# A change to a kernel

A Trainium2 kernel in raw Bass. Each change is traced through the code before it is run; then its result is given, and at the end why.

## The inputs

From the reference program:

~~~python
kernel_name = 'mk_xattn_ffn_d2_seqx_r8_8b9961'
~~~

The reference program's inputs, by name, type and shape:

~~~text
x: float32 [32, 64, 512]
ctx_4096: float32 [32, 64, 512]
mask_1x1xSxS2_ff0: float32 [1, 1, 64, 64]
L0_xattn_Wq_w: float32 [512, 512]
L0_xattn_Wq_b: float32 [512]
L0_xattn_Wk_w: float32 [512, 512]
L0_xattn_Wk_b: float32 [512]
L0_xattn_fn_w: float32 [512]
L0_xattn_qn_w: float32 [512]
L0_xattn_kn_w: float32 [512]
L0_ffn_c1_w: float32 [16, 512]
L0_ffn_c2_w: float32 [1792, 16]
L0_ffn_w1: float32 [1792, 512]
L0_ffn_w2t: float32 [1792, 512]
L1_xattn_Wq: float32 [4096, 512]
L1_xattn_Wk: float32 [1024, 512]
L1_xattn_Wv: float32 [1024, 512]
L1_xattn_Wo: float32 [512, 4096]
L1_xattn_q_norm_w: float32 [128]
L1_xattn_k_norm_w: float32 [128]
L1_ffn_weight: float32 [512, 512]
L1_ffn_bias: float32 [512]
L1_ffn_centroids: float32 [64, 512]
L1_ffn_assignments: int32 [512]
~~~

## The kernel

This version passes the check below. Parts that the changes do not touch are left out, as marked.

~~~python
from contextlib import ExitStack
import numpy as np
import concourse.bass as bass
from concourse import mybir
F32 = mybir.dt.float32
F32R = mybir.dt.float32r
BF16 = mybir.dt.bfloat16
I32 = mybir.dt.int32
ALU = mybir.AluOpType
ACT = mybir.ActivationFunctionType
AX = mybir.AxisListType
P = 128
D = 512
KD = D // P
ROWS = 2048
S = 64
CHUNK = 512
TPC = CHUNK // P
NCH = ROWS // CHUNK
# ... lines 20 to 22 left out
QC = 448
# ... lines 24 to 28 left out
H = 32
KVH = 8
HD = 128
G = H // KVH
# ... lines 33 to 37 left out
def split_mm(pe, out, a_hi, a_lo, b_hi, b_lo, first, last):
    pe.matmul(out, a_hi, b_hi, start=first, stop=False)
    pe.matmul(out, a_lo, b_hi, start=False, stop=False)
    return pe.matmul(out, a_hi, b_lo, start=False, stop=last)
class Prep:
    def __init__(self, nc, ctx, mem):
        self.m = mem
        sem = lambda n: ctx.enter_context(nc.semaphore(n))
        self.var = sem("ln_var_steps")
        self.rstd, self.norm, self.ps = sem("ln_rstd"), sem("ln_norm"), sem("xT_ps")
        self.hi, self.lo = sem("xT_hi_done"), sem("xT_lo_done")
    def dve_stats(self, dve, p, cn):
        m = self.m
        for t in range(TPC):
            ins = dve.bn_stats(m.ln_st[:, t, :], m.x[:, bass.ts(cn * TPC + t, D)])
        ins.then_inc(self.var, 1)
        dve.wait_ge(self.var, 3 * p + 1)
        dve.memset(m.ln_ve[:, :], LN_EPS)
        for t in range(TPC):
            ins = dve.bn_aggr(m.ln_mv[:, t, :], m.ln_st[:, t, :])
        ins.then_inc(self.var, 1)
        dve.wait_ge(self.var, 3 * p + 2)
        dve.tensor_scalar(m.ln_ve[:, :], m.ln_mv[:, :, 1], LN_EPS, None, ALU.add).then_inc(self.var, 1)
    def pool_rstd(self, pool, p):
        m = self.m
        pool.wait_ge(self.var, 3 * p + 3)
        pool.tensor_tensor(m.ln_rs[:, :], m.ln_ve[:, :], m.neg_half[:, 0:TPC], ALU.pow).then_inc(self.rstd, 1)
    def dve_norm(self, dve, p, cn):
        m = self.m
        dve.wait_ge(self.rstd, p + 1)
        for t in range(TPC):
# ... lines 69 to 92 stand in the diff
    m = Mem()
    sb = lambda n, s, d=F32: ctx.enter_context(nc.sbuf_tensor(n, s, d))
    m.x = sb("x_res", [P, NT * D])
    m.xT_hi, m.xT_lo = sb("xT_hi", [P, KD, CHUNK], F32R), sb("xT_lo", [P, KD, CHUNK], F32R)
# ... lines 97 to 99 left out
    m.neg_half = sb("neg_half", [P, TPC * G])
# ... lines 101 to 103 left out
    m.bank = [ctx.enter_context(nc.psum_tensor(f"bank{i}", [P, 512], F32)) for i in range(8)]
    return m
def stage_l0_attention(nc, m, prep, fw, a):
    with ExitStack() as ctx:
        sb = lambda n, s, d=F32: ctx.enter_context(nc.sbuf_tensor("a0_" + n, s, d))
        sem = lambda n: ctx.enter_context(nc.semaphore("a0_" + n))
        bq_bank, bk_bank, bxT, bcT, bqT, bkT, b_s, b_att = m.bank
# ... lines 111 to 118 left out
        fnw, wqk = sb("fnw", [P, D]), sb("wqk", [P, D])
# ... lines 120 to 123 left out
        xT_hi, cT_hi, qT_hi, kT_hi = (m.xT_hi[:, :, n * P:(n + 1) * P] for n in range(4))
        xT_lo, cT_lo, qT_lo, kT_lo = (m.xT_lo[:, :, n * P:(n + 1) * P] for n in range(4))
        qb, kb, kw, sq = sb("qb", [P, D]), sb("kb", [P, D]), sb("kw", [P, D]), sb("sq", [P, D])
        prob = sb("prob", [P, P])
# ... lines 128 to 131 left out
        qrs = sb("qrs", [P, 1])
# ... lines 133 to 140 left out
        s_xT, s_cT, s_xTh, s_cTh, s_cTl = sem("xT_ps"), sem("cT_ps"), sem("xT_hi_ok"), sem("cT_hi_ok"), sem("xcT_ok")
# ... lines 142 to 144 left out
        s_qT, s_kT, s_qTh, s_kTh, s_kTl = sem("qT_ps"), sem("kT_ps"), sem("qT_hi_ok"), sem("kT_hi_ok"), sem("qkT_ok")
        s_s, s_nmx, s_p, s_rden = sem("s_ps"), sem("scores_max_steps"), sem("prob_ok"), sem("rden_ok")
# ... lines 147 to 150 left out
        def run(body, tail=None):
            def go(eng):
                body(0, first=True)
                with eng.Fori(1, NT - 2) as n:
                    body(n)
                body(NT - 2, ahead=False)
                body(NT - 1, ahead=False, project=False)
                if tail:
                    tail(NT - 1)
            return go
# ... lines 161 to 179 left out
        def _(pool):
# ... lines 181 to 191 left out
            def normalise(n):
                pool.wait_ge(xc_in, (n + 1) * 32)
                pool.tensor_tensor(cw, craw[:, bass.ts(n % 2, D)], fnw[:, :], ALU.mult).then_inc(s_cw, 1)
# ... lines 195 to 198 left out
            def features_lo(n):
                pool.wait_ge(s_f, n + 1)
                pool.tensor_tensor(f_lo[:, bass.ts(n % RING, D)], f, f_hi[:, bass.ts(n % RING, D)],
                                   ALU.subtract).then_inc(s_fl, 1)
            def project_qk(n):
                pool.wait_ge(s_kb, n + 1)
                pool.tensor_tensor(kw[:, :], kb[:, :], wqk[:, :], ALU.mult).then_inc(s_kw, 1)
                pool.wait_ge(s_qkve, n + 1)
                pool.tensor_tensor(qkrs[:, :], qkve[:, :], m.neg_half[:, 0:2], ALU.pow).then_inc(s_qkrs, 1)
            def body(n, first=False, ahead=True, project=True):
                if ahead:
                    normalise(n + 2)
                if project:
                    project_qk(n + 1)
                if project and not ahead:
                    prep.pool_rstd(pool, 0)
                if ahead:
                    features_lo(n + 2)
                pool.wait_ge(w1h_ok, n + 1)
                pool.tensor_tensor(fw.w1_lo[:, bass.ts(n, QC)], w1_raw[:, :], fw.w1_hi[:, bass.ts(n, QC)],
                                   ALU.subtract).then_inc(w1l_ok, 1)
                if project and not ahead:
                    split_c1_c2()
# ... lines 222 to 226 left out
            def split_c1_c2():
                pool.wait_ge(ch_ok, 2)
                pool.tensor_tensor(fw.c1_lo[:, :, :], fw.c1_raw[:, :, :], fw.c1_hi[:, :, :], ALU.subtract).then_inc(cl_ok, 1)
                pool.wait_ge(cl_ok, 1)
                pool.tensor_tensor(fw.c2st[64:96, :], fw.c2_raw[64:96, :], fw.c2st[64:96, :], ALU.subtract).then_inc(cl_ok, 1)
# ... lines 232 to 234 left out
        def _(act):
# ... lines 236 to 240 left out
            act.dma_start(wqk[:, :], a.l0_knw.partition_broadcast(P)).then_inc(const_in, 16)
            act.dma_start(w1_raw[:, :], a.w1[:, 0:QC]).then_inc(w1_in, 16)
            def normalise(n):
# ... lines 244 to 248 left out
                act.activation(f_hi[:, bass.ts(n % RING, D)], cw, ACT.Copy, scale=crs[:, :]).then_inc(s_f, 1)
# ... lines 250 to 260 left out
            def scale_keys(n):
                act.wait_ge(s_kw, n + 1)
                act.wait_ge(s_qkrs, n + 1)
                act.activation(kn, kw[:, :], ACT.Copy, scale=qkrs[:, 1:2]).then_inc(s_kn, 1)
            def qk_T(n):
                act.wait_ge(s_qT, n + 1)
                act.copy(qT_hi[:, :, :], blk(bqT)).then_inc(s_qTh, 1)
                act.wait_ge(s_kT, n + 1)
                act.copy(kT_hi[:, :, :], blk(bkT)).then_inc(s_kTh, 1)
            def body(n, first=False, ahead=True, project=True):
                if ahead:
                    normalise(n + 2)
                if project:
                    squares(n + 1)
                act.wait_ge(s_nmx, n * 2 + 2)
                act.activation(prob[:, :], prob[:, :], ACT.Exp, bias=nmx[:, :], accum_out=den[:, :]).then_inc(s_p, 1)
                if not first:
                    act.wait_ge(w1l_ok, n)
                    act.dma_start(w1_raw[:, :], a.w1[:, bass.ts(n, QC)]).then_inc(w1_in, 16)
                if ahead:
                    rows_T(n + 2)
                if project:
                    scale_keys(n + 1)
                if ahead:
                    features_T(n + 2)
                if project:
                    qk_T(n + 1)
                else:
                    prep.act_hi(act, 0, m.bank[2:6])
                act.wait_ge(s_pT, n + 1)
                act.copy(pT_hi[:, :], b_pT).then_inc(s_pTh, 1)
                act.wait_ge(w1_in, (n + 1) * 16)
                act.copy(fw.w1_hi[:, bass.ts(n, QC)], w1_raw[:, :]).then_inc(w1h_ok, 1)
                if project and not ahead:
                    act.wait_ge(c_in, 96)
                    act.copy(fw.c1_hi[:, :, :], fw.c1_raw[:, :, :]).then_inc(ch_ok, 1)
                    act.copy(fw.c2st[:, :], fw.c2_raw[0:RK3, :]).then_inc(ch_ok, 1)
# ... lines 298 to 311 left out
        def _(dve):
            def normalise(n):
# ... lines 314 to 320 left out
                dve.tensor_scalar(ve[:, :], mv[:, 1:2], LN_EPS, None, ALU.add).then_inc(s_ve, 1)
                dve.wait_ge(s_css, n + 1)
                dve.tensor_scalar(cve[:, :], css[:, :], 1.0 / D, L0_EPS, ALU.mult, ALU.add).then_inc(s_cve, 1)
                dve.wait_ge(s_rs, n + 1)
                dve.tensor_scalar(xn, xt, mv[:, 0:1], rs[:, :], ALU.subtract, ALU.mult).then_inc(s_xn, 1)
            def rows_T(n):
# ... lines 327 to 329 left out
                dve.tensor_tensor(cT_lo[:, :, :], blk(bcT), cT_hi[:, :, :], ALU.subtract).then_inc(s_cTl, 1)
# ... lines 331 to 348 left out
            def body(n, first=False, ahead=True, project=True):
                if ahead:
                    normalise(n + 2)
                if project:
                    biases(n + 1)
                dve.wait_ge(s_s, n + 1)
                dve.scalar_tensor_tensor(prob[:, :], b_s[:, 0:P], qrs[:, :], off[:, :], ALU.mult, ALU.add).then_inc(s_nmx, 1)
                dve.wait_ge(s_nmx, n * 2 + 1)
                dve.tensor_reduce(nmx[:, :], prob[:, :], AX.X, ALU.max, negate=True).then_inc(s_nmx, 1)
                if project:
                    mean_squares(n + 1)
                if not first:
                    attended(n - 1)
                if ahead:
                    rows_T(n + 2)
                if not first:
                    dve.wait_ge(s_x, n)
                dve.wait_ge(s_p, n + 1)
                dve.reciprocal(rden[:, :], den[:, :]).then_inc(s_rden, 1)
                if project:
                    dve.wait_ge(s_qkrs, n + 2)
                    dve.tensor_copy(qrs[:, :], qkrs[:, 0:1])
                    if not ahead:
                        prep.dve_stats(dve, 0, 0)
                    qk_T(n + 1)
                    if not ahead:
                        prep.dve_norm(dve, 0, 0)
                else:
                    prep.dve_lo(dve, 0, m.bank[2:6])
                dve.wait_ge(s_pTh, n + 1)
                dve.tensor_tensor(pT_lo[:, :], b_pT, pT_hi[:, :], ALU.subtract).then_inc(s_pTl, 1)
# ... lines 380 to 401 left out
        def _(pe):
# ... lines 403 to 436 left out
            def body(n, first=False, ahead=True, project=True):
                if project:
                    project_qk(n + 1)
                pe.wait_ge(s_kTl, n + 1)
                if not first:
                    pe.wait_ge(s_pTl, n)
                for k in range(KD):
                    ins = split_mm(pe, b_s[:, 0:P], qT_hi[:, k, :], qT_lo[:, k, :], kT_hi[:, k, :], kT_lo[:, k, :],
                                   k == 0, k == KD - 1)
                ins.then_inc(s_s, 1)
                if ahead:
                    rows_T(n + 2)
                if not first:
                    attend(n - 1)
                if project:
                    q_T(n + 1)
                else:
                    prep.pe_transpose(pe, 0, m.bank[2:6])
                pe.wait_ge(s_p, n + 1)
                pe.transpose(b_pT, prob[:, :], m.ident[:, :]).then_inc(s_pT, 1)
                if project:
                    k_T(n + 1)
# ... lines 459 to 466 left out
def stage_sparse_ffn(nc, m, prep, fw, a):
    with ExitStack() as ctx:
        sb = lambda n, s, d=F32: ctx.enter_context(nc.sbuf_tensor("f0_" + n, s, d))
        sem = lambda n: ctx.enter_context(nc.semaphore("f0_" + n))
        bank = m.bank
        i_banks, h_banks, hT_banks, o_banks = bank[0:2], bank[2:4], bank[4:6], bank[6:8]
        low_bank = bank[7]
        prep_banks = [bank[0], bank[1], bank[4], bank[5]]
# ... lines 475 to 479 left out
        PW = NI * D // NP
# ... lines 481 to 498 left out
        def _(sp):
# ... lines 500 to 503 left out
            sp.wait_ge(prep.ps, (NCH + 1) * KD)
            sp.dma_start(m.xln[:, :, :], a.l1_wq[0]).then_inc(m.next_in, 16)
        @block.gpsimd
        def _(pool):
# ... lines 508 to 511 left out
            def rank_marks(n, q):
                pool.wait_ge(s_eq, n * NQ + q + 1)
                pool.tensor_tensor(rank[q % 2][:, :].rearrange("p (b s) -> p b s", s=SPARSE),
                                   eq[q % 2][:, :].rearrange("p (b s) -> p b s", s=SPARSE),
                                   desc[:, :].unsqueeze(1).broadcast_to([P, BPQ, SPARSE]), ALU.mult).then_inc(s_rank, 1)
            def split_w2(n):
                cols = slice(n * PW, (n + 1) * PW)
                pool.wait_ge(wh_ok, n + 1)
                pool.tensor_tensor(w2_lo[:, cols], raw[n % 2], w2_hi[:, cols], ALU.subtract).then_inc(wl_ok, 1)
# ... lines 521 to 559 left out
        def _(dve):
            blocks = lambda ap: ap.rearrange("p (b s) -> p b s", s=SPARSE)
            def find_max(n, q):
# ... lines 563 to 565 left out
                dve.tensor_reduce(bmax[q % 2][:, :], inter, AX.X, ALU.max).then_inc(s_max, 1)
# ... lines 567 to 570 left out
            def select(n, q):
# ... lines 572 to 574 left out
                dve.tensor_reduce(rmax[q % 2][:, :], rk, AX.X, ALU.max).then_inc(s_rmax, 1)
# ... lines 576 to 580 left out
                dve.scalar_tensor_tensor(h[:, q * QC:(q + 1) * QC], h_banks[q % 2][:, 0:QC], 0.0, rank[q % 2][:, :],
                                         ALU.max, ALU.mult).then_inc(s_hm, 1)
            def hidden_lo(n, g):
                w = TG[g].stop - TG[g].start
                dve.wait_ge(s_hTh, n * NQ + g + 1)
                dve.tensor_tensor(hT_lo[:, TG[g], :], hT_banks[g % 2][:, 0:w * P].rearrange("p (j s) -> p j s", s=P),
                                  hT_hi[:, TG[g], :], ALU.subtract).then_inc(s_hTl, 1)
            def add_out(n, odd):
                dve.wait_ge(s_o, n + 1)
                xt = m.x[:, bass.ts(n, D)]
                dve.tensor_tensor(xt, o_banks[odd][:, :], xt, ALU.add).then_inc(s_x, 1)
            def chunk(c, first=False):
                dve.wait_ge(s_lowh, c + 1)
                dve.tensor_tensor(low[32:64, :], low_bank[32:64, :], low[32:64, :], ALU.subtract).then_inc(s_lowl, 1)
# ... lines 595 to 618 left out
        def _(pe):
# ... lines 620 to 627 left out
            def out_rows(n, g, odd, free=True, split=False):
# ... lines 629 to 633 left out
                for j in range(TG[g].start, TG[g].stop):
                    cols = slice(j * D, (j + 1) * D)
# ... lines 636 to 639 left out
            def block_scores(c, t, n, q, before, first):
                cols = slice(q * QC, (q + 1) * QC)
# ... lines 642 to 645 left out
                pe.matmul(i_banks[q % 2][:, 0:QC], low[:, t * P:(t + 1) * P], c2st[:, cols], start=True, stop=True).then_inc(s_i, 1)
            def hidden(n, q, t, before):
                rows, cols = slice(t * P, (t + 1) * P), slice(q * QC, (q + 1) * QC)
# ... lines 649 to 654 left out
            def chunk(c, first=False):
                for k in range(KD):
                    ins = split_mm(pe, low_bank[0:RK3, :], c1_hi[:, k, :], c1_lo[:, k, :], m.xT_hi[:, k, :], m.xT_lo[:, k, :],
                                   k == 0, k == KD - 1)
                ins.then_inc(s_low, 1)
                for t in range(TPC):
# ... lines 661 to 673 left out
                    if t == TPC - 1:
                        pe.wait_ge(s_eq, (n + 1) * NQ)
                        pe.wait_ge(s_hTl, n * NQ)
                        prep.pe_transpose(pe, c + 1, prep_banks)
                    if before:
                        out_rows(n - 1, NQ - 1, **old)
                prep.wait_ready(pe, c + 1)
                pe.wait_ge(s_x, (c + 1) * TPC - 2)
            chunk(0, first=True)
            with pe.Fori(1, NCH) as c:
# ... lines 684 to 689 left out
def stage_l1_attention(nc, m, prep, a):
    p0 = NCH
    with ExitStack() as ctx:
        sb = lambda n, s, d=F32: ctx.enter_context(nc.sbuf_tensor("a1_" + n, s, d))
        sem = lambda n: ctx.enter_context(nc.semaphore("a1_" + n))
        bank = m.bank
        q_raw, kv_raw, o_raw = sb("q_raw", [P, KD, G * HD]), sb("kv_raw", [P, KD, 2 * HD]), sb("o_raw", [P, G, D])
        wq_hi, wq_lo = sb("wq_hi", [P, KD, G * HD], F32R), sb("wq_lo", [P, KD, G * HD], F32R)
        wkv_hi, wkv_lo = sb("wkv_hi", [P, KD, 2 * HD], F32R), sb("wkv_lo", [P, KD, 2 * HD], F32R)
        wo_hi, wo_lo = sb("wo_hi", [P, G, D], F32R), sb("wo_lo", [P, G, D], F32R)
        craw = sb("craw", [P, KD, CHUNK])
        cT_hi, cT_lo = sb("cT_hi", [P, KD, CHUNK], F32R), sb("cT_lo", [P, KD, CHUNK], F32R)
        qT_hi, qT_lo = sb("qT_hi", [P, G, CHUNK], F32R), sb("qT_lo", [P, G, CHUNK], F32R)
# ... lines 703 to 709 stand in the diff
        oT_hi, oT_lo = sb("oT_hi", [P, TPC, G * P], F32R), sb("oT_lo", [P, TPC, G * P], F32R)
        mask, wqk, knw = sb("mask", [P, P]), sb("wqk", [P, 1]), sb("knw", [P, 1])
        kss, kve, krs = sb("kss", [P, TPC]), sb("kve", [P, TPC]), sb("krs", [P, TPC])
        qss, qve, qrs = sb("qss", [P, TPC * G]), sb("qve", [P, TPC * G]), sb("qrs", [P, TPC * G])
        nmx, den, rden = sb("nmx", [P, TPC * G]), sb("den", [P, TPC * G]), sb("rden", [P, TPC * G])
# ... lines 715 to 717 left out
        woh_ok, wol_ok, s_cTh, s_cTl = sem("wo_hi_ok"), sem("wo_ok"), sem("cT_hi_ok"), sem("cT_ok")
        s_kv, s_kvact, s_vl, s_kve, s_krs, s_kn = (sem("kv_ps"), sem("kv_act"), sem("v_ok"), sem("kve_ok"),
                                                   sem("krs_ok"), sem("kn_ok"))
        s_kT, s_kTh, s_kTl = sem("kT_ps"), sem("kT_hi_ok"), sem("kT_ok")
# ... lines 722 to 739 stand in the diff
                sp.dma_start(q_raw[:, :, :], a.l1_wq[n % KVH]).then_inc(q_in, 16)
                sp.dma_start(kv_raw[:, :, :], a.l1_wkv[n % KVH]).then_inc(kv_in, 16)
            sp.dma_start(kv_raw[:, :, :], a.l1_wkv[0]).then_inc(kv_in, 16)
            sp.dma_start(q_raw[:, :, :], a.l1_wq[1]).then_inc(q_in, 16)
            sp.dma_start(o_raw[:, :, :], a.l1_wo[0]).then_inc(o_in, 16)
            sp.dma_start(wqk[:, :], a.l1_qnw).then_inc(const_in, 16)
            sp.dma_start(knw[:, :], a.l1_knw).then_inc(const_in, 16)
            sp.wait_ge(mask_ok, 1)
            sp.dma_start(mask[0:S, 0:S], a.mask).then_inc(const_in, 16)
            sp.dma_start(mask[S:P, S:P], a.mask).then_inc(const_in, 16)
            sp.wait_ge(wkvl_ok, 1)
            sp.dma_start(kv_raw[:, :, :], a.l1_wkv[1]).then_inc(kv_in, 16)
            with sp.Fori(1, NIT) as i:
# ... lines 753 to 756 left out
                sp.dma_start(o_raw[:, :, :], a.l1_wo[i % KVH]).then_inc(o_in, 16)
        @block.gpsimd
        def _(pool):
            def split_kv(n):
                pool.wait_ge(wkvh_ok, n + 1)
                pool.tensor_tensor(wkv_lo[:, :, :], kv_raw[:, :, :], wkv_hi[:, :, :], ALU.subtract).then_inc(wkvl_ok, 1)
            def split_q(n):
                pool.wait_ge(wqh_ok, n + KD)
                pool.tensor_tensor(wq_lo[:, :, :], q_raw[:, :, :], wq_hi[:, :, :], ALU.subtract).then_inc(wql_ok, 1)
            def split_o(n):
                pool.wait_ge(woh_ok, n + 1)
                pool.tensor_tensor(wo_lo[:, :, :], o_raw[:, :, :], wo_hi[:, :, :], ALU.subtract).then_inc(wol_ok, 1)
            def split_ctx(c):
                pool.wait_ge(s_cTh, c + 1)
                pool.tensor_tensor(cT_lo[:, :, :], craw[:, :, :], cT_hi[:, :, :], ALU.subtract).then_inc(s_cTl, 1)
            def roots(n):
                pool.wait_ge(s_kve, n + 1)
# ... lines 774 to 789 stand in the diff
                    roots(i + 1)
            pool.memset(mask[:, :], OFF).then_inc(mask_ok, 1)
            split_ctx(0)
            split_kv(0)
# ... lines 794 to 806 stand in the diff
                act.wait_ge(kv_in, (n + 1) * 16)
                act.copy(wkv_hi[:, :, :], kv_raw[:, :, :]).then_inc(wkvh_ok, 1)
            def split_q(n):
                act.wait_ge(q_in, n * 16)
                act.copy(wq_hi[:, :, :], q_raw[:, :, :]).then_inc(wqh_ok, 1)
            def split_o(n):
                act.wait_ge(o_in, (n + 1) * 16)
                act.wait_ge(s_x, n * TPC + 1)
                act.copy(wo_hi[:, :, :], o_raw[:, :, :]).then_inc(woh_ok, 1)
            def split_ctx(c):
                act.wait_ge(c_in, (c + 1) * 16)
                act.copy(cT_hi[:, :, :], craw[:, :, :]).then_inc(s_cTh, 1)
            def query(n, j):
                act.wait_ge(s_q, n * G + j + 1)
                act.copy(qT_hi[:, j, :], q_banks[j][:, :])
                act.activation(q2[:, j, :], q_banks[j][:, :], ACT.Square).then_inc(s_qact, 1)
            def keys_values(n):
                for b in range(2):
# ... lines 825 to 827 left out
                    for u in range(2):
                        ins = act.activation(kn[:, 2 * b + u, :], kv[:, u, 0:HD], ACT.Square,
                                             accum_out=kss[:, 2 * b + u:2 * b + u + 1])
# ... lines 831 to 839 stand in the diff
                                         accum_out=den[:, t * G + j:t * G + j + 1])
                ins.then_inc(s_e, 1)
            def probs_T(i, t):
                act.wait_ge(s_pT, i * TPC + t + 1)
                act.copy(pT_hi[t % 2][:, :], pT_banks[t % 2][:, :]).then_inc(s_pTh, 1)
# ... lines 845 to 858 stand in the diff
                if more:
                    query(i + 1, 1)
                exps(i, 3)
                if more:
                    query(i + 1, 2)
                probs_T(i, 0)
                probs_T(i, 1)
                if more:
                    query(i + 1, 3)
                    split_q(i + 2)
                outputs(i, 0)
                outputs(i, 1)
                probs_T(i, 2)
                probs_T(i, 3)
                if more:
                    act.wait_ge(s_kv, (i + 2) * 2)
                    split_kv(i + 2)
                outputs(i, 2)
                outputs(i, 3)
                if more:
                    keys_values(i + 1)
# ... lines 880 to 885 stand in the diff
                act.copy(wq_hi[:, k, :], m.xln[:, k, :]).then_inc(wqh_ok, 1)
            split_ctx(0)
            split_kv(0)
            for j in range(G):
                query(0, j)
            split_q(1)
            act.wait_ge(s_kv, 2)
            split_kv(1)
# ... lines 894 to 908 stand in the diff
                dve.wait_ge(s_o, i * TPC + t + 1)
                xt = m.x[:, bass.ts(c * TPC + t, D)]
                dve.tensor_tensor(xt, o_banks[t % 2][:, :], xt, ALU.add).then_inc(s_x, 1)
            def query(n, j):
                dve.wait_ge(s_qact, n * G + j + 1)
                dve.tensor_tensor(qT_lo[:, j, :], q_banks[j][:, :], qT_hi[:, j, :], ALU.subtract).then_inc(s_ql, 1)
            def query_sums(n):
                for t in range(TPC):
                    dve.wait_ge(s_qss, n * TPC + t + 1)
                    ins = dve.tensor_reduce(qss[:, t * G:(t + 1) * G],
                                            sq_banks[t][:, :].rearrange("p (j f) -> p j f", j=G), AX.X, ALU.add)
                ins.then_inc(s_qsum, 1)
                dve.wait_ge(s_qsum, n + 1)
                dve.tensor_scalar(qve[:, :], qss[:, :], HD * L1_EPS, None, ALU.add).then_inc(s_qve, 1)
            def values(n):
                for b in range(2):
                    dve.wait_ge(s_kvact, n * 2 + b + 1)
                    kv = kv_banks[b][:, :].rearrange("p (t w) -> p t w", t=2)
                    dve.tensor_tensor(v_lo[:, 2 * b:2 * b + 2, :], kv[:, :, HD:], v_hi[:, 2 * b:2 * b + 2, :],
                                      ALU.subtract).then_inc(s_vl, 1)
                dve.tensor_scalar(kve[:, :], kss[:, :], 1.0 / HD, L1_EPS, ALU.mult, ALU.add).then_inc(s_kve, 1)
            def keys(n):
                dve.wait_ge(s_krs, n + 1)
                for t in range(TPC):
                    ins = dve.tensor_scalar(kn[:, t, :], kv_banks[t // 2][:, (t % 2) * 2 * HD:(t % 2) * 2 * HD + HD],
                                            krs[:, t:t + 1], None, ALU.mult)
# ... lines 935 to 952 stand in the diff
            def probs_T(i, t):
                dve.wait_ge(s_pTh, i * TPC + t + 1)
                dve.tensor_tensor(pT_lo[t % 2][:, :], pT_banks[t % 2][:, :], pT_hi[t % 2][:, :],
                                  ALU.subtract).then_inc(s_pTl, 1)
            def outputs(i, t):
# ... lines 958 to 972 stand in the diff
                denominators(i, 1)
                if more:
                    query(i + 1, 0)
                denominators(i, 2)
                if more:
                    query(i + 1, 1)
                denominators(i, 3)
                if more:
                    query(i + 1, 2)
                probs_T(i, 0)
# ... lines 983 to 992 stand in the diff
                outputs(i, 3)
                if more:
                    values(i + 1)
                add_out(c, i, 0)
                if more:
                    keys(i + 1)
                add_out(c, i, 1)
                if more:
                    keys_T(i + 1)
                add_out(c, i, 2)
                add_out(c, i, 3)
            dve.memset(nmx[:, :], 0.0).then_inc(s_x, 1)
            for k in range(KD):
                dve.wait_ge(wqh_ok, k + 1)
                ins = dve.tensor_tensor(wq_lo[:, k, :], m.xln[:, k, :], wq_hi[:, k, :], ALU.subtract)
            ins.then_inc(wql_ok, 1)
            dve.wait_ge(const_in, 64)
            dve.tensor_tensor(wqk[:, :], wqk[:, :], knw[:, :], ALU.mult).then_inc(wqk_ok, 1)
            dve.wait_ge(wqk_ok, 1)
            for j in range(G):
                query(0, j)
            query_sums(0)
# ... lines 1015 to 1036 stand in the diff
            def keys_values(n):
                pe.wait_ge(wkvl_ok, n + 1)
                pe.wait_ge(s_ql, n * G + 2)
                for t in range(TPC):
                    rows = slice(t * P, (t + 1) * P)
                    out = kv_banks[t // 2][:, (t % 2) * 2 * HD:(t % 2 + 1) * 2 * HD]
                    for k in range(KD):
                        ins = split_mm(pe, out, cT_hi[:, k, rows], cT_lo[:, k, rows], wkv_hi[:, k, :], wkv_lo[:, k, :],
# ... lines 1045 to 1047 left out
            def query_squares_T(n, first=False):
                pe.wait_ge(s_ql, (n + 1) * G)
                if not first:
                    pe.wait_ge(s_pTl, n * TPC)
                for t in range(TPC):
                    for j in range(G):
                        ins = pe.transpose(sq_banks[t][:, j * P:(j + 1) * P], q2[:, j, t * P:(t + 1) * P], m.ident[:, :])
                    ins.then_inc(s_qss, 1)
            def keys_T(n):
                pe.wait_ge(s_kn, n + 1)
# ... lines 1058 to 1079 stand in the diff
                ins.then_inc(s_pT, 1)
            def attend(i, t):
                pe.wait_ge(s_pTl, i * TPC + t + 1)
                if t == 0:
                    pe.wait_ge(s_vl, (i + 1) * 2)
# ... lines 1085 to 1091 stand in the diff
                if t == 0:
                    pe.wait_ge(wol_ok, i + 1)
                    if not last:
                        pe.wait_ge(s_qve, i + 2)
# ... lines 1096 to 1098 left out
                for j in range(G):
                    cols = slice(j * P, (j + 1) * P)
# ... lines 1101 to 1116 stand in the diff
                    query(i + 1, 3)
                attend(i, 0)
                attend(i, 1)
                probs_T(i, 2)
                probs_T(i, 3)
                if more:
                    if switch:
                        pe.wait_ge(s_cTl, c + 2)
                    keys_values(i + 1)
                    query_squares_T(i + 1)
                attend(i, 2)
                attend(i, 3)
                out_rows(i, 0, not more)
                out_rows(i, 1, not more)
                if more:
                    keys_T(i + 1)
                out_rows(i, 2, not more)
                out_rows(i, 3, not more)
            for j in range(G):
                query(0, j, first=True)
            pe.wait_ge(s_cTl, 1)
# ... lines 1138 to 1150 stand in the diff
        sem = lambda n: ctx.enter_context(nc.semaphore("f1_" + n))
        WF = NCL + D
        HF = WF // 2
# ... lines 1154 to 1169 left out
        xT_banks, a_banks, b_banks, cnt_bank, col_bank = m.bank[0:2], m.bank[2:4], m.bank[4:6], m.bank[6], m.bank[7]
# ... lines 1171 to 1175 left out
        s_l, s_d, s_nmx, s_e = sem("logits_ps"), sem("dense_ps"), sem("max_steps"), sem("exp_ok")
# ... lines 1177 to 1183 left out
        def run(eng, step):
            step(0, 0, first=True, early=True)
            step(1, 1, early=True)
            with eng.Fori(1, NT // 2 - 1) as pair:
                step(pair * 2, 0)
                step(pair * 2 + 1, 1)
            step(NT - 2, 0, left=1)
            step(NT - 1, 1, left=0)
        @block.sync
        def _(sp):
# ... lines 1194 to 1197 left out
            with sp.Fori(0, DVE_TILES) as n:
# ... lines 1199 to 1202 left out
        def _(pool):
# ... lines 1204 to 1206 left out
            def add_bias(n, e):
                pool.wait_ge(s_gated, n + 1)
                dn = dense[:, bass.ts(n, D)]
                pool.tensor_tensor(dn, dn, bias_row[e][:, :], ALU.add).then_inc(s_dense, 1)
# ... lines 1211 to 1227 left out
            with pool.Fori(0, POOL_TILES) as n:
                dn, xt = dense[:, bass.ts(n + DVE_TILES, D)], m.x[:, bass.ts(n + DVE_TILES, D)]
                pool.tensor_tensor(dn, dn, col_sel[:, :], ALU.mult).then_inc(s_out_p, 1)
                pool.wait_ge(s_out_p, n * 2 + 1)
                pool.tensor_tensor(xt, xt, dn, ALU.add).then_inc(s_out_p, 1)
        @block.scalar
        def _(act):
# ... lines 1235 to 1237 left out
            def exps(n, e):
                act.wait_ge(s_nmx, n * 2 + 2)
                act.activation(ex[e][:, :], a_banks[e][:, 0:NCL], ACT.Exp, scale=10.0, bias=nmx10[e][:, :],
                               accum_out=den[e][:, :]).then_inc(s_e, 1)
            def gate_rows(n, e, first=False):
# ... lines 1243 to 1249 left out
                act.activation(bias_row[e][:, :], bias[:, :], ACT.Copy, scale=row_sel[e][:, :]).then_inc(s_gated, 1)
# ... lines 1251 to 1267 left out
        def _(dve):
            def variance(n, e):
# ... lines 1270 to 1274 left out
                dve.tensor_scalar(ve[e][:, :], mv[e][:, 1:2], LN_EPS, None, ALU.add).then_inc(s_ve, 1)
            def normalise(n, e):
                dve.wait_ge(s_rs, n + 1)
                dve.tensor_scalar(xn[e][:, :], m.x[:, bass.ts(n, D)], mv[e][:, 0:1], rs[e][:, :],
                                  ALU.subtract, ALU.mult).then_inc(s_xn, 1)
            def rows_T(n, e):
                dve.wait_ge(s_xh, n + 1)
                dve.tensor_tensor(xT_lo[e][:, :, :], xT_banks[e][:, :].rearrange("p (k s) -> p k s", k=KD),
                                  xT_hi[e][:, :, :], ALU.subtract).then_inc(s_xl, 1)
            def largest(n, e):
                dve.wait_ge(s_l, n + 1)
                dve.tensor_reduce(nmx[e][:, :], a_banks[e][:, 0:NCL], AX.X, ALU.max, negate=True).then_inc(s_nmx, 1)
                dve.wait_ge(s_nmx, n * 2 + 1)
                dve.tensor_scalar(nmx10[e][:, :], nmx[e][:, :], 10.0, None, ALU.mult).then_inc(s_nmx, 1)
            def hits(n, e):
                dve.wait_ge(s_e, n + 1)
                dve.reciprocal(rden[e][:, :], den[e][:, :]).then_inc(s_hit, 1)
                dve.wait_ge(s_hit, n * 3 + 1)
                dve.tensor_scalar(hit[e][:, :], ex[e][:, :], rden[e][:, :], 0.01, ALU.mult, ALU.is_gt).then_inc(s_hit, 1)
                dve.wait_ge(s_hit, n * 3 + 2)
                dve.tensor_reduce(row_sel[e][:, :], hit[e][:, :], AX.X, ALU.max).then_inc(s_hit, 1)
# ... lines 1296 to 1312 left out
            for k in range(KD):
                dve.wait_ge(wh_ok, k + 1)
                dve.tensor_tensor(w_lo[:, k, :], w_raw[:, k, :], w_hi[:, k, :], ALU.subtract).then_inc(wl_ok, 1)
# ... lines 1316 to 1329 left out
            with dve.Fori(0, DVE_TILES) as n:
                dn, xt = dense[:, bass.ts(n, D)], m.x[:, bass.ts(n, D)]
                dve.tensor_tensor(dn, dn, col_sel[:, :], ALU.mult).then_inc(s_out, 1)
                dve.wait_ge(s_out, n * 2 + 1)
                dve.tensor_tensor(xt, xt, dn, ALU.add).then_inc(s_out, 1)
# ... lines 1335 to 1361 left out
def network(nc, a):
    with ExitStack() as ctx:
        m = persistent(nc, ctx)
        prep = Prep(nc, ctx, m)
# ... lines 1366 to 1420 left out
~~~

## The check

Each version is built for the chip and then run in the instruction-level simulator with its race detector on. The run must end, and the outputs must be finite and agree with the reference within bounds. A version can fail by a data race, a semaphore race, a deadlock, NaN or inf, wrong values, a read of memory that it has not written, or a refusal by the build. The simulator fills memory that was never written with NaN and refuses most reads of bytes that still belong to an earlier tile.

## Change 1, to the kernel above

~~~diff
--- before.py
+++ after.py
@@ -69,24 +69,24 @@
             ins = dve.tensor_scalar(m.xln[:, t, :], m.x[:, bass.ts(cn * TPC + t, D)], m.ln_mv[:, t, 0:1],
                                     m.ln_rs[:, t:t + 1], ALU.subtract, ALU.mult)
         ins.then_inc(self.norm, 1)
-    def pe_transpose(self, pe, p, banks):
+    def pe_transpose(self, pe, p, banks, ks=range(KD)):
         m = self.m
         pe.wait_ge(self.norm, p + 1)
-        for k in range(KD):
+        for k in ks:
             for t in range(TPC):
                 ins = pe.transpose(banks[k][:, t * P:(t + 1) * P], m.xln[:, t, k * P:(k + 1) * P], m.ident[:, :])
             ins.then_inc(self.ps, 1)
-    def act_hi(self, act, p, banks):
-        for k in range(KD):
+    def act_hi(self, act, p, banks, ks=range(KD)):
+        for k in ks:
             act.wait_ge(self.ps, p * KD + k + 1)
             act.copy(self.m.xT_hi[:, k, :], banks[k][:, :]).then_inc(self.hi, 1)
-    def dve_lo(self, dve, p, banks):
-        for k in range(KD):
+    def dve_lo(self, dve, p, banks, ks=range(KD)):
+        for k in ks:
             dve.wait_ge(self.hi, p * KD + k + 1)
             dve.tensor_tensor(self.m.xT_lo[:, k, :], banks[k][:, :], self.m.xT_hi[:, k, :],
                               ALU.subtract).then_inc(self.lo, 1)
-    def wait_ready(self, pe, p):
-        pe.wait_ge(self.lo, (p + 1) * KD)
+    def wait_ready(self, pe, p, k=KD - 1):
+        pe.wait_ge(self.lo, p * KD + k + 1)
 class Mem:
     pass
 def persistent(nc, ctx):
@@ -703,7 +703,7 @@
         q2 = sb("q2", [P, G, CHUNK])
         v_hi, v_lo = sb("v_hi", [P, TPC, HD], F32R), sb("v_lo", [P, TPC, HD], F32R)
         kn = sb("kn", [P, TPC, HD])
-        kT_hi, kT_lo = sb("kT_hi", [P, CHUNK], F32R), sb("kT_lo", [P, CHUNK], F32R)
+        kT = sb("kT", [P, TPC, 2, P], F32R)
         prob = sb("prob", [P, TPC, G * P])
         pT_hi = [sb(f"pT_hi{n}", [P, G * P], F32R) for n in range(2)]
         pT_lo = [sb(f"pT_lo{n}", [P, G * P], F32R) for n in range(2)]
@@ -722,18 +722,28 @@
         s_q, s_qact, s_ql, s_qss, s_qve, s_qrs = (sem("q_ps"), sem("q_act"), sem("q_ok"), sem("qss_ps"),
                                                   sem("qve_ok"), sem("qrs_ok"))
         s_qsum = sem("qsum_ok")
-        s_s, s_sS, s_nmx, s_e, s_rden, s_p = (sem("s_ps"), sem("scores_ok"), sem("nmx_ok"), sem("exp_ok"),
-                                              sem("rden_ok"), sem("prob_ok"))
+        s_s, s_sc, s_e, s_rden, s_p = (sem("s_ps"), sem("scores_steps"), sem("exp_ok"), sem("rden_ok"), sem("prob_ok"))
         s_pT, s_pTh, s_pTl = sem("pT_ps"), sem("pT_hi_ok"), sem("pT_ok")
         s_pv, s_oTh, s_oTl, s_o, s_x = sem("pv_ps"), sem("oT_hi_ok"), sem("oT_ok"), sem("o_ps"), sem("x_ok")
         block = ctx.enter_context(nc.Block())
-        s_banks = [bank[6], bank[7], bank[4], bank[5]]
+        s_banks = [bank[6:8], bank[4:6], bank[6:8], bank[4:6]]
         q_banks = [bank[2], bank[3], bank[0], bank[1]]
         sq_banks = [bank[0], bank[1], bank[6], bank[7]]
         kv_banks, kT_bank = [bank[2], bank[3]], bank[2]
         pT_banks, pv_banks, o_banks = [bank[6], bank[7]], [bank[4], bank[5]], [bank[0], bank[1]]
-        prep_banks = bank[0:4]
+        prep_banks = [bank[2], bank[3], bank[0], bank[1]]
         NIT = NCH * KVH
+        def run(eng, body, chunk_start=None):
+            with eng.Fori(0, NCH - 1) as c:
+                if chunk_start:
+                    chunk_start(c)
+                with eng.Fori(0, KVH - 2) as g:
+                    body(c, c * KVH + g)
+                body(c, c * KVH + KVH - 2, norm=True)
+                body(c, c * KVH + KVH - 1, switch=True)
+            with eng.Fori(0, KVH - 1) as g:
+                body(NCH - 1, g + (NIT - KVH))
+            body(NCH - 1, NIT - 1, more=False)
         @block.sync
         def _(sp):
             def load_qkv(n):
@@ -774,16 +784,17 @@
                 pool.tensor_tensor(krs[:, :], kve[:, :], m.neg_half[:, 0:TPC], ALU.pow).then_inc(s_krs, 1)
                 pool.wait_ge(s_qve, n + 1)
                 pool.tensor_tensor(qrs[:, :], qve[:, :], m.neg_half[:, :], ALU.pow).then_inc(s_qrs, 1)
-            def body(c, i, switch=False, more=True):
-                if switch:
-                    prep.pool_rstd(pool, p0 + c + 1)
-                    split_ctx(c + 1)
+            def body(c, i, norm=False, switch=False, more=True):
                 for t in range(TPC):
+                    if switch and t == 2:
+                        split_ctx(c + 1)
                     pool.wait_ge(s_rden, i * TPC + t + 1)
                     pt = prob[:, t, :].rearrange("p (j s) -> p j s", j=G)
                     pool.tensor_tensor(pt, pt, rden[:, t * G:(t + 1) * G].unsqueeze(2).broadcast_to([P, G, P]),
                                        ALU.mult).then_inc(s_p, 1)
                 split_o(i)
+                if norm:
+                    prep.pool_rstd(pool, p0 + c + 1)
                 if more:
                     split_q(i + 2)
                     split_kv(i + 2)
@@ -794,13 +805,7 @@
             roots(0)
             split_q(1)
             split_kv(1)
-            with pool.Fori(0, NCH - 1) as c:
-                with pool.Fori(0, KVH - 1) as g:
-                    body(c, c * KVH + g)
-                body(c, c * KVH + KVH - 1, switch=True)
-            with pool.Fori(0, KVH - 1) as g:
-                body(NCH - 1, g + (NIT - KVH))
-            body(NCH - 1, NIT - 1, more=False)
+            run(pool, body)
         @block.scalar
         def _(act):
             def split_kv(n):
@@ -831,9 +836,10 @@
                     ins.then_inc(s_kvact, 1)
             def keys_T(n):
                 act.wait_ge(s_kT, n + 1)
-                act.activation(kT_hi[:, :], kT_bank[:, :], ACT.Copy, scale=wqk[:, :]).then_inc(s_kTh, 1)
+                act.activation(kT[:, :, 0, :], kT_bank[:, :].rearrange("p (t s) -> p t s", t=TPC), ACT.Copy,
+                               scale=wqk[:, :]).then_inc(s_kTh, 1)
             def exps(i, t):
-                act.wait_ge(s_nmx, i * TPC + t + 1)
+                act.wait_ge(s_sc, (i * TPC + t) * 3 + 3)
                 for j in range(G):
                     pt = prob[:, t, j * P:(j + 1) * P]
                     ins = act.activation(pt, pt, ACT.Exp, bias=nmx[:, t * G + j:t * G + j + 1],
@@ -845,14 +851,16 @@
             def outputs(i, t):
                 act.wait_ge(s_pv, i * TPC + t + 1)
                 act.copy(oT_hi[:, t, :], pv_banks[t % 2][:, :]).then_inc(s_oTh, 1)
-            def body(c, i, switch=False, more=True):
+            def body(c, i, norm=False, switch=False, more=True):
+                split_o(i)
+                if switch:
+                    prep.act_hi(act, p0 + c + 1, prep_banks, range(0, 2))
+                exps(i, 0)
+                if switch:
+                    prep.act_hi(act, p0 + c + 1, prep_banks, range(2, KD))
+                exps(i, 1)
                 if switch:
                     split_ctx(c + 1)
-                split_o(i)
-                if switch:
-                    prep.act_hi(act, p0 + c + 1, prep_banks)
-                exps(i, 0)
-                exps(i, 1)
                 if more:
                     query(i + 1, 0)
                 exps(i, 2)
@@ -880,6 +888,9 @@
                     keys_T(i + 1)
             def load_ctx(c):
                 act.dma_start(craw[:, :, :], a.ctxT[c]).then_inc(c_in, 16)
+            def load_next_ctx(c):
+                act.wait_ge(s_cTl, c + 1)
+                load_ctx(c + 1)
             load_ctx(0)
             act.wait_ge(m.next_in, 16)
             for k in range(KD):
@@ -894,15 +905,7 @@
             keys_values(0)
             act.wait_ge(wqk_ok, 1)
             keys_T(0)
-            with act.Fori(0, NCH - 1) as c:
-                act.wait_ge(s_cTl, c + 1)
-                load_ctx(c + 1)
-                with act.Fori(0, KVH - 1) as g:
-                    body(c, c * KVH + g)
-                body(c, c * KVH + KVH - 1, switch=True)
-            with act.Fori(0, KVH - 1) as g:
-                body(NCH - 1, g + (NIT - KVH))
-            body(NCH - 1, NIT - 1, more=False)
+            run(act, body, load_next_ctx)
         @block.vector
         def _(dve):
             def add_out(c, i, t):
@@ -935,18 +938,19 @@
                 ins.then_inc(s_kn, 1)
             def keys_T(n):
                 dve.wait_ge(s_kTh, n + 1)
-                dve.scalar_tensor_tensor(kT_lo[:, :], kT_bank[:, :], wqk[:, :], kT_hi[:, :],
-                                         ALU.mult, ALU.subtract).then_inc(s_kTl, 1)
+                dve.scalar_tensor_tensor(kT[:, :, 1, :], kT_bank[:, :].rearrange("p (t s) -> p t s", t=TPC), wqk[:, :],
+                                         kT[:, :, 0, :], ALU.mult, ALU.subtract).then_inc(s_kTl, 1)
             def scores(i, t):
                 dve.wait_ge(s_s, i * TPC + t + 1)
-                for j in range(G):
-                    cols = slice(j * P, (j + 1) * P)
-                    ins = dve.scalar_tensor_tensor(prob[:, t, cols], s_banks[t][:, cols],
-                                                   qrs[:, t * G + j:t * G + j + 1], mask[:, :], ALU.mult, ALU.add)
-                ins.then_inc(s_sS, 1)
-                dve.wait_ge(s_sS, i * TPC + t + 1)
+                for h in range(2):
+                    for j in range(G):
+                        pt, col = prob[:, t, j * P:(j + 1) * P], (j % 2) * 2 * P + h * P
+                        ins = dve.scalar_tensor_tensor(pt, s_banks[t][j // 2][:, col:col + P], qrs[:, t * G + j:t * G + j + 1],
+                                                       pt if h else mask[:, :], ALU.mult, ALU.add)
+                    ins.then_inc(s_sc, 1)
+                    dve.wait_ge(s_sc, (i * TPC + t) * 3 + h + 1)
                 dve.tensor_reduce(nmx[:, t * G:(t + 1) * G], prob[:, t, :].rearrange("p (j s) -> p j s", j=G),
-                                  AX.X, ALU.max, negate=True).then_inc(s_nmx, 1)
+                                  AX.X, ALU.max, negate=True).then_inc(s_sc, 1)
             def denominators(i, t):
                 dve.wait_ge(s_e, i * TPC + t + 1)
                 dve.reciprocal(rden[:, t * G:(t + 1) * G], den[:, t * G:(t + 1) * G]).then_inc(s_rden, 1)
@@ -958,15 +962,14 @@
                 dve.wait_ge(s_oTh, i * TPC + t + 1)
                 dve.tensor_tensor(oT_lo[:, t, :], pv_banks[t % 2][:, :], oT_hi[:, t, :],
                                   ALU.subtract).then_inc(s_oTl, 1)
-            def body(c, i, switch=False, more=True):
-                if switch:
-                    prep.dve_stats(dve, p0 + c + 1, c + 1)
-                    prep.dve_norm(dve, p0 + c + 1, c + 1)
+            def body(c, i, norm=False, switch=False, more=True):
                 dve.wait_ge(s_qrs, i + 1)
                 scores(i, 0)
                 if switch:
-                    prep.dve_lo(dve, p0 + c + 1, prep_banks)
+                    prep.dve_lo(dve, p0 + c + 1, prep_banks, range(0, 2))
                 scores(i, 1)
+                if switch:
+                    prep.dve_lo(dve, p0 + c + 1, prep_banks, range(2, KD))
                 scores(i, 2)
                 denominators(i, 0)
                 scores(i, 3)
@@ -983,10 +986,14 @@
                 probs_T(i, 1)
                 if more:
                     query(i + 1, 3)
+                if norm:
+                    prep.dve_stats(dve, p0 + c + 1, c + 1)
                 outputs(i, 0)
                 outputs(i, 1)
                 probs_T(i, 2)
                 probs_T(i, 3)
+                if norm:
+                    prep.dve_norm(dve, p0 + c + 1, c + 1)
                 if more:
                     query_sums(i + 1)
                 outputs(i, 2)
@@ -1015,22 +1022,18 @@
             values(0)
             keys(0)
             keys_T(0)
-            with dve.Fori(0, NCH - 1) as c:
-                with dve.Fori(0, KVH - 1) as g:
-                    body(c, c * KVH + g)
-                body(c, c * KVH + KVH - 1, switch=True)
-            with dve.Fori(0, KVH - 1) as g:
-                body(NCH - 1, g + (NIT - KVH))
-            body(NCH - 1, NIT - 1, more=False)
+            run(dve, body)
         @block.tensor
         def _(pe):
-            def query(n, j, first=False):
+            def query(n, j, first=False, fresh=None):
                 if j == 0:
                     pe.wait_ge(wql_ok, n + 1)
                 if j == 2 and not first:
                     pe.wait_ge(s_x, (n - 1) * TPC + 1)
                 cols = slice(j * HD, (j + 1) * HD)
                 for k in range(KD):
+                    if fresh is not None:
+                        prep.wait_ready(pe, fresh, k)
                     ins = split_mm(pe, q_banks[j][:, :], wq_hi[:, k, cols], wq_lo[:, k, cols],
                                    m.xT_hi[:, k, :], m.xT_lo[:, k, :], k == 0, k == KD - 1)
                 ins.then_inc(s_q, 1)
@@ -1058,22 +1061,25 @@
                 for t in range(TPC):
                     ins = pe.transpose(kT_bank[:, t * P:(t + 1) * P], kn[:, t, :], m.ident[:, :])
                 ins.then_inc(s_kT, 1)
-            def scores(i):
-                pe.wait_ge(s_kTl, i + 1)
-                pe.wait_ge(s_ql, (i + 1) * G)
-                pe.wait_ge(s_qve, i + 1)
-                for t in range(TPC):
-                    rows = slice(t * P, (t + 1) * P)
-                    for j in range(G):
-                        ins = split_mm(pe, s_banks[t][:, j * P:(j + 1) * P], qT_hi[:, j, rows], qT_lo[:, j, rows],
-                                       kT_hi[:, rows], kT_lo[:, rows], True, True)
-                    ins.then_inc(s_s, 1)
+            def scores(i, t):
+                if t == 0:
+                    pe.wait_ge(s_kTl, i + 1)
+                    pe.wait_ge(s_ql, (i + 1) * G)
+                    pe.wait_ge(s_qve, i + 1)
+                if t >= 2:
+                    pe.wait_ge(s_sc, (i * TPC + t - 2) * 3 + 2)
+                rows = slice(t * P, (t + 1) * P)
+                for j in range(G):
+                    out = s_banks[t][j // 2][:, (j % 2) * 2 * P:(j % 2 + 1) * 2 * P]
+                    pe.matmul(out, qT_hi[:, j, rows], kT[:, t, :, :], start=True, stop=False)
+                    ins = pe.matmul(out[:, 0:P], qT_lo[:, j, rows], kT[:, t, 0, :], start=False, stop=True)
+                ins.then_inc(s_s, 1)
             def probs_T(i, t):
                 pe.wait_ge(s_p, i * TPC + t + 1)
                 if t >= 2:
                     pe.wait_ge(s_pTl, i * TPC + t - 1)
                 else:
-                    pe.wait_ge(s_sS, i * TPC + t + 1)
+                    pe.wait_ge(s_sc, (i * TPC + 2) * 3 + 2)
                 for j in range(G):
                     cols = slice(j * P, (j + 1) * P)
                     ins = pe.transpose(pT_banks[t % 2][:, cols], prob[:, t, cols], m.ident[:, :])
@@ -1085,7 +1091,7 @@
                 if t >= 2:
                     pe.wait_ge(s_oTl, i * TPC + t - 1)
                 else:
-                    pe.wait_ge(s_sS, i * TPC + t + 3)
+                    pe.wait_ge(s_sc, (i * TPC + 3) * 3 + 2)
                 split_mm(pe, pv_banks[t % 2][:, :], v_hi[:, t, :], v_lo[:, t, :], pT_hi[t % 2][:, :],
                          pT_lo[t % 2][:, :], True, True).then_inc(s_pv, 1)
             def out_rows(i, t, last):
@@ -1101,16 +1107,28 @@
                     ins = split_mm(pe, o_banks[t % 2][:, :], oT_hi[:, t, cols], oT_lo[:, t, cols],
                                    wo_hi[:, j, :], wo_lo[:, j, :], j == 0, j == G - 1)
                 ins.then_inc(s_o, 1)
-            def body(c, i, switch=False, more=True):
-                scores(i)
+            def body(c, i, norm=False, switch=False, more=True):
+                p = p0 + c + 1
+                scores(i, 0)
+                scores(i, 1)
                 if switch:
+                    prep.pe_transpose(pe, p, prep_banks, range(0, 2))
+                    scores(i, 2)
                     pe.wait_ge(s_x, i * TPC + 1)
-                    prep.pe_transpose(pe, p0 + c + 1, prep_banks)
-                    prep.wait_ready(pe, p0 + c + 1)
-                if more:
-                    query(i + 1, 0)
+                    prep.pe_transpose(pe, p, prep_banks, range(2, KD))
+                    scores(i, 3)
+                    query(i + 1, 0, fresh=p)
                     query(i + 1, 1)
                     query(i + 1, 2)
+                elif more:
+                    query(i + 1, 0)
+                    scores(i, 2)
+                    query(i + 1, 1)
+                    scores(i, 3)
+                    query(i + 1, 2)
+                else:
+                    scores(i, 2)
+                    scores(i, 3)
                 probs_T(i, 0)
                 probs_T(i, 1)
                 if more:
@@ -1138,13 +1156,7 @@
             keys_values(0)
             query_squares_T(0, first=True)
             keys_T(0)
-            with pe.Fori(0, NCH - 1) as c:
-                with pe.Fori(0, KVH - 1) as g:
-                    body(c, c * KVH + g)
-                body(c, c * KVH + KVH - 1, switch=True)
-            with pe.Fori(0, KVH - 1) as g:
-                body(NCH - 1, g + (NIT - KVH))
-            body(NCH - 1, NIT - 1, more=False)
+            run(pe, body)
 def stage_gated_ffn(nc, m, a):
     with ExitStack() as ctx:
         sb = lambda n, s, d=F32: ctx.enter_context(nc.sbuf_tensor("f1_" + n, s, d))
~~~

### Trace

1. Hunks in order.
- `Prep`: `pe_transpose`, `act_hi` and `dve_lo` take `ks`; `wait_ready` takes `k`.
- Buffers: `kT_hi`, `kT_lo` become `kT` [P, 4, 2, 128].
- Semaphores and banks: `s_sS`, `s_nmx` merge into `s_sc`; `s_banks` are pairs 6-7, 4-5, 6-7, 4-5; `prep_banks` are 2, 3, 0, 1; `run` is added.
- Pool: `split_ctx` moves to t == 2, `pool_rstd` goes to the `norm` body.
- ACT: `keys_T` writes `kT[:, :, 0, :]`, `exps` waits on `s_sc`, `act_hi` is split, `split_ctx` comes later, `load_next_ctx` is added.
- DVE: `keys_T` writes half 1, `scores` runs two passes, stats and norm move to `norm`.
- PE: `query` gets `fresh`, `scores` is per tile, the waits of `probs_T` and `attend` change, and the queries are interleaved with the scores.

2. Arithmetic of the scores. For tile t and head j the first matmul writes 256 columns: q_hi·k_hi, then q_hi·k_lo. The second adds q_lo·k_hi into `out[:, 0:P]` with start=False, whose bits were set by the first. For j=1 the start clears the bank's bits again, but j=0 is already complete and its data stays. DVE computes half0·qrs+mask, then half1·qrs+pt. The column is (j%2)*256 + h*128: j=3, h=1 gives 384 in the second bank, which matches. The three split products all appear. Each output is 1 KiB inside a 2 KiB bank.

3. `s_sc` counts. Each tile gives three increments, all from DVE. For i=0, t=0 they are 1, 2 (waits 1, 2) and 3 (the reduce). `exps(0,0)` waits 3; t=1 waits 6. At i=5, t=2 (tile 22), the passes end at 67 and 68, the reduce at 69. For the last i=31, t=3 the reduce gives 384, which is what `exps` waits for. The in-place second pass is protected by the wait after the first.

4. Score banks. Tile 2 reuses 6-7 and waits `(i * TPC + t - 2) * 3 + 2`, which for i=0 is 2: both passes of tile 0 have read. Tile 3 waits 5, both passes of tile 1. `probs_T` on 6-7 waits for tile 2's second pass (8), and `attend` on 4-5 waits for tile 3's (11). These uses are ordered. The squares in 6-7 are closed by `pe.wait_ge(s_qve, i + 1)`. The exact `oTl` wait in `out_rows` is in lines left out.

5. Normalisation for the next chunk. At c=0 the norm body is i=6 and p=5. DVE stats follow `query(7,3)`; Pool reaches `pool_rstd` after its four products and `split_o(6)`, neither of which needs `dve_norm`. `dve_norm` then gets `rstd` 6. The rows belong to chunk 1, which `add_out` of chunk 0 does not write. Earlier transposes of `m.xln` precede `ps` and `hi`, and DVE waited for `hi`. No cycle and no overlap here.

6. Switch body, i=7, p=5. PE issues scores 0 and 1, transposes k=0,1 into banks 2,3 (free by `s_kTl`), scores 2, waits `s_x` 29, then transposes k=2,3 into banks 0,1. The initial memset plus 28 additions make 29. ACT copies k=0,1 before `exps(7,0)` and k=2,3 after it; DVE has `lo` 0,1 between scores 0 and 1. PE scores 3 needs DVE scores 1, which needs `hi` 22, which needs only transposes already issued. `query(8,0,fresh=5)` waits lo 21, 22, 23, 24, all produced before DVE's scores 2. Bank 2 is released at lo 21. This does not deadlock.

7. Context split. ACT copies `craw` into `cT_hi` after `exps(7,1)`; Pool waits `s_cTh` 2 before t=2. The load was issued at the start of the chunk after `s_cTl` 1. PE waits `s_cTl` 2 before `keys_values(8)`. Pool's t=0 and t=1 need only DVE denominators 0 and 1, so this side also advances.

8. Does moving the queries among the scores free `qT_hi` too early? PE in an ordinary body, i=0: scores(0,0), scores(0,1), `query(i + 1, 0)`, scores(0,2), `query(i + 1, 1)`, scores(0,3). Scores(0,2) reads `qT_hi[:, j, rows]` for j=0..3 with columns 256:384, and scores(0,3) reads 384:512. `qT_hi` is one buffer [P, G, CHUNK], with no alternation by n.

9. The writer is ACT `query(n, j)`: `act.wait_ge(s_q, n * G + j + 1)`, then `act.copy(qT_hi[:, j, :], q_banks[j][:, :])`, all 512 columns. ACT's order is `exps(0,0)`, `exps(0,1)`, `query(1,0)`, `exps(0,2)`, `query(1,1)`, `exps(0,3)`. For `query(1,0)` the waits passed are `s_sc` 6 and `s_q` 5. `s_q` 5 is incremented by PE's `query(1,0)`, which stands before scores(0,2). `s_sc` 6 is DVE's reduce of tile 1, before DVE waits `s_s` 3. In the old order all four score tiles preceded `query(i + 1, 0)` on PE, so `s_q` covered the reads; now it does not.

10. Could another wait close it? ACT's `split_o(0)` waits `o_in` and `s_x` 1, both early. `s_ql` orders PE after the writers of i, not the writer of i+1 after PE. The first ACT wait that implies scores(0,2) is `exps(0,2)` with `s_sc` 9, after the copy. PE's own wait before scores(0,2), `s_sc` 2, bounds only its start. Nothing orders the read of `qT_hi[:, 0, 256:384]` with its overwrite. If ACT won, tile 2 would use head 0 of the next group. The same copy is unordered with scores(0,3), and ACT `query(1,1)` after `s_sc` 9 is unordered with scores(0,3) as well.

11. The low half differs. DVE runs `scores(i, 3)`, which waits `s_s` 4, before its `query(i + 1, 0)`, so `qT_lo` is overwritten only after PE's reads. `q2` is read by the transposes of the earlier group, long before. Only `qT_hi` is exposed. In the switch body `query(i + 1, 0, fresh=p)` follows scores(i,3), so that body and the last one are sound; the ordinary and norm bodies are not.

12. Operands. The moving operand `kT[:, t, :, :]` is 256 contiguous float32r elements against a [P, 256] output. The sizes agree; the Trainium skill does not say whether the builder wants equal ranks. The DVE instructions take one tensor from PSUM and one from SBUF, which is allowed. Small risk remains there.

13. Weighing. The bank, count and progress checks close. The unordered overwrite of `qT_hi` by ACT against PE's scores 2 and 3 exists in every ordinary body from i=0, whatever the timing, so a race detector is expected to report it before any value comparison. Wrong values would follow only if the copy actually won. The forecast is a data race on `qT_hi`.

Verdict before the run: it fails with a data race (chance of passing: 7 in 100).

### Result

The version failed with a data race.

~~~text
RaceCondition: Single-core race (core 0)
WRITE(a1_qT_hi) without proper synchronization with prior op READ(a1_qT_hi) which is PE instruction #2897, but this WRITE is only synchronized with PE instructions through #2896.
Prior Instruction I-5085 :  PE Matmult wait:S[a1_scores_steps]>=R[PE_tmp_5082] out=[dt.float32@bank6_set:[[512, 128], [1, 256]]] in=[dt.float32r@a1_kT_set+512:[[1024, 128], [1, 256]], dt.float32r@a1_qT_hi_set+256:[[2048, 128], [1, 128]]] start_tensor_calc=True stop_tensor_calc=False tile_size=(128, 128) tile_position=(0, 0) 
Current Instruction I-3439 : ACT TensorCopy wait:S[a1_q_ps]>=R[Activation_tmp_3436] out=[dt.float32r@a1_qT_hi_set:[[2048, 128], [1, 512]]] in=[dt.float32@bank2_set:[[512, 128], [1, 512]]] 
~~~

## Trying a fix

Steps 9 and 10 found this: the WRITE from bank2 is ACT `query(i + 1, 0)`; the READ, PE #2897 at `a1_qT_hi_set+256`, is the first matmul of scores tile 2, head 0. `a1_q_ps` covers PE only through #2896. ACT needs a wait on the scores' completion.

~~~diff
--- before.py
+++ after.py
@@ -863,4 +863,5 @@
                     split_ctx(c + 1)
                 if more:
+                    act.wait_ge(s_s, (i + 1) * TPC)
                     query(i + 1, 0)
                 exps(i, 2)
~~~

`s_s` reaches (i + 1) * TPC only when tile 3 is scored, so all four ACT copies of the next group follow every read of `qT_hi`. PE reaches tile 3 without needing those copies; it needs DVE's tile 1 passes, and in the switch body the earlier `act_hi`. No cycle shows. Later increments of `s_s` follow the counted ones on PE. The risk is a second fault in left-out lines or later bodies. Chance of passing: 88 in 100.

The patched version passed the check.

The patched version passed, which confirms in the simulator that the wait on `s_s` orders the four `qT_hi` copies and brings no deadlock; it was not run on a chip. The patch cures the fault and keeps PE's interleaving. In the ordinary and norm bodies it gives up the overlap of `exps(i, 2)` with tile 3's scores, since ACT now waits ahead of it; in the switch body `s_q` already came after tile 3. The wait and `query(i + 1, 0)` could stand after `exps(i, 2)` instead.

## Why change 1 failed

The overview page of the Trainium skill gives the deciding rule: engines run independently and are ordered only by semaphores. Before the change, `scores(i)` issued all four tiles ahead of the query, and matmuls complete in program order, so `s_q` also covered the reads.

A chip would be exposed too (not run). PE runs a whole query between tiles 2 and 3, so ACT can replace head 0 before tile 3 reads it.

The trace in hindsight. The forecast before the run was right, and steps 8 to 10 decided it. The counts recheck: `s_q` 5, `s_sc` 6 for tile 1 and 9 for tile 2, 384 at the end, `s_x` 29, and `hi` 22.

The further exposures that step 10 named, the head 0 copy and `query(1,1)` against `scores(0,3)`, are gone from the patched version, because its wait on `s_s` covers all four tiles. The rank doubt of step 12 is settled for build and simulator, since the patched version passes with those matmuls unchanged. Step 4 left the exact `oTl` wait in `out_rows` to unseen lines; the pass closes it in the simulator only.

To carry over. When instructions of one engine are reordered around its reads of a buffer, check whether the semaphore that releases the buffer's writer on another engine is still incremented after all of those reads, or whether another wait ahead of the write covers them.
